# A change to a kernel

A Trainium2 kernel in raw Bass. Each change is traced through the code before it is run; then its result is given, and at the end why.

## The inputs

From the reference program:

~~~python
kernel_name = 'mk_metaformer_d1_conv_nchw256_r4_5e6be4'
~~~

The reference program's inputs, by name, type and shape:

~~~text
x: float32 [8, 64, 16, 16]
L0_conv_w_qkv: float32 [192, 64]
L0_conv_w_dw: float32 [192, 1, 5, 5]
L0_conv_w_pw: float32 [24, 8, 8]
L0_conv_w_proj: float32 [64, 128]
L0_conv_bn_gamma: float32 [64]
L0_conv_bn_beta: float32 [64]
L0_conv_bn_mean: float32 [64]
L0_conv_bn_var: float32 [64]
L0_ffn_Wg: float32 [64, 8]
L0_ffn_bg: float32 [8]
L0_ffn_W1: float32 [8, 64, 256]
L0_ffn_b1: float32 [8, 256]
L0_ffn_W2: float32 [8, 256, 64]
L0_ffn_b2: float32 [8, 64]
~~~

## The kernel

This version passes the check below. Parts that the changes do not touch are left out, as marked.

~~~python
from contextlib import ExitStack
import concourse.bass as bass
from concourse import mybir
import numpy as np
F32 = mybir.dt.float32
F32R = mybir.dt.float32r
ALU = mybir.AluOpType
ACT = mybir.ActivationFunctionType
AX = mybir.AxisListType
B, C, H, W = 8, 64, 16, 16
N = H * W
G, I = 24, 8
QKV = G * I
DY = DX = 5
PAD = DY // 2
HEADS = 16
HD = HEADS * I
HH = HD // 2
KW = HH + 1
NW = HD + HEADS
E, HID, KC = 8, 256, 2
PAIRS = B // 2
PARTS = 2
OF_PART = PAIRS // PARTS
TILES = 4
PT = TILES * 128
LN_C_EPS, LN_T_EPS, BN_EPS, ATT_EPS = 1e-6, 1e-5, 1e-5, 1e-15
C_HEAD = 0
C_PAR = C_HEAD + HEADS
C_IOTA = C_PAR + 2
C_OWN = C_IOTA + E
C_BEFORE = C_OWN + 1
C_END = C_BEFORE + 1
LOW = 64
SPAN = 11
BLOCK = 4
SHIFTS = 8
LATE_SIZE = 4608
# ... lines 39 to 51 left out
def build(nc, x, w_qkv, w_dw, w_pw, w_proj, vectors, wg, w1, b1, w2, b2, consts, select, out):
    ctx = ExitStack()
    with ctx:
        def sb(name, shape, dt=F32):
            return ctx.enter_context(nc.sbuf_tensor(name, shape, dt))
        def sem(name):
            return ctx.enter_context(nc.semaphore(name))
        X = sb("X", [128, 4 * N])
        CEN = sb("CEN", [128, 128])
        IDT = sb("IDT", [128, 128])
        CST = sb("CST", [128, C_END])
        SEL = sb("SEL", [DX * I, SPAN * I])
        WD = sb("WD", [DX * I, G * DY])
        PW = sb("PW", [128, G, I])
        WQ = sb("WQ", [128, QKV])
        WQC = sb("WQC", [128, QKV])
        WARM = sb("WARM", [128, 128])
        WP = sb("WP", [128, C])
        VEC = sb("VEC", [128, 4 * C + E])
        WG = sb("WG", [128, E])
# ... lines 72 to 75 left out
        INV = sb("INV", [128, 2, C])
        BIAS = sb("BIAS", [128, C])
        HALF = sb("HALF", [128, C])
        EULER = sb("EULER", [128, 16])
        EPS1 = sb("EPS1", [128, 1])
        WPS = sb("WPS", [128, 2, C])
        WPM = sb("WPM", [128, 1])
        WGS = sb("WGS", [128, 2, E], F32R)
        WT = sb("WT", [2 * OF_PART * E, PARTS, N])
        W1H, W1L = sb("W1H", [128, E * HID], F32R), sb("W1L", [128, E * HID], F32R)
        PWQ = sb("PWQ", [128, 3, 2, I])
        RS = sb("RS", [128, SHIFTS, 2 * 3 * DY])
        BANDS = sb("BANDS", [128, 3 * 2 * DY, SHIFTS * I])
        SUM = sb("SUM", [128, 64])
        LATE = sb("LATE", [128, LATE_SIZE])
        XP = sb("XP", [128, 4 * N])
        WY = sb("WY", [128, 4, N])
        STATS = sb("STATS", [128, 16, 6])
        VAR1 = sb("VAR1", [128, 4, 16])
        DEV1 = sb("DEV1", [128, 16])
        NWT = sb("NWT", [128, 3, 16])
        R1 = sb("R1", [128, 8, 2])
        MS = sb("MS", [128, 16, 3 * HD])
        MSQ = sb("MSQ", [128, PAIRS, 3, 8, BLOCK, I])
        HEADWISE = sb("HEADWISE", [128, 3 * 2 * 640 + 2 * 4 * 512])
        QP = HEADWISE[:, 0:3840].rearrange("p (q g s j t) -> p q g s j t", q=3, g=2, s=PAIRS, j=5)
        CV = HEADWISE[:, 3840:].rearrange("p (n r t) -> p n r t", n=2, r=4)
        XB = sb("XB", [128, 2, 16, C])
        XBM = sb("XBM", [128, 16])
        SQ2 = sb("SQ2", [128, 2, TILES, C + 1])
        KR = sb("KR", [128, PAIRS, 4, HD])
        VM = sb("VM", [128, PAIRS, 2, 4, 2, KW])
        KV = sb("KV", [128, 2, 2, NW])
        DEN = sb("DEN", [128, 2, TILES, HEADS])
        SM = sb("SM", [128, PAIRS, 2, TILES])
        XS = sb("XS", [128, PAIRS, PT], F32R)
        PLACE = sb("PLACE", [128, 16, E], mybir.dt.uint32)
        GAP = sb("GAP", [128, 5, 16])
        WDN = sb("WDN", [128, 2, PAIRS, 2, E])
        taken = [0]
        def late(*dims):
            first = taken[0]
            taken[0] += int(np.prod(dims))
            assert taken[0] <= LATE_SIZE
            names = " ".join("abcde"[:len(dims)])
            return LATE[:, first:taken[0]].rearrange(f"p ({names}) -> p {names}", **dict(zip("abcde", dims)))
        HRING, IN_MS = 16, 12
        SIZE_H, SIZE_W = (HRING - IN_MS) * PT, 2 * E * N
        hidden_more = HEADWISE[:, 0:SIZE_H].rearrange("p (a b) -> p a b", b=PT)
        WB = HEADWISE[:, SIZE_H:SIZE_H + SIZE_W].rearrange("p (a b c) -> p a b c", a=2, b=E)
        X2 = HEADWISE[:, SIZE_H + SIZE_W:SIZE_H + SIZE_W + 8 * 2 * C].rearrange("p (a b c) -> p a b c", a=8, b=2)
        XC2 = HEADWISE[:, SIZE_H + SIZE_W + 8 * 2 * C:SIZE_H + SIZE_W + 12 * 2 * C].rearrange("p (a b c) -> p a b c", a=2, c=C)
        QT = late(2, 2, N)
        ATT = late(2, TILES, HD)
        ATTT = late(2, PT)
        XHL = late(2, TILES, 2, C)
        LOGITS = late(16, E)
        LARGEST = late(16, E)
        ONEHOT = late(2, 16, E)
        def hidden(n):
            slot = n % HRING
            return MS[:, :, :].rearrange("p j c -> p (j c)")[:, PT * slot:PT * slot + PT] if slot < IN_MS \
                else hidden_more[:, slot - IN_MS, :]
        WH = W1[:, 0:2 * PT].rearrange("p (k t) -> p k t", k=2)
        outs = XP[:, :].rearrange("p (s n) -> p s n", s=PAIRS)
        PAR = CST[:, C_PAR:C_PAR + 2]
        PS = ctx.enter_context(nc.psum_tensor("PS", [128, 8, 512], F32))
        SOFTMAX_PARTS = slice(0, OF_PART * TILES), slice(OF_PART * TILES, PAIRS * TILES)
        STATS_BANKS, WQC_BANK, WARM_BANK = (0, 1, 6, 2), 7, 7
        WARM_UPS, WARM_UPS_BEFORE_QKV, WARM_UPS_BEFORE_CONV, TILE_BANKS = 3, 6, 4, (7, 5)
        RS_BANK = 3
        XT_BANKS = (5, 1)
        QKV_BANKS = (0, 1), (2, 6), (3, 4), (5, 7)
        TURNED_BANKS = (0, 1), (2, 6), (3, 4)
        CONV_BANKS = (5, 7, 0, 1), (6, 2, 3, 4)
        BACK_BANKS, BACK_Q_BANKS = (0, 7, 5, 1), (3, 4)
        CHAIN_BANK = (6, 0, 2, 4)
        H_FEW, H_MANY, FEW = (6, 7), (0, 1, 6, 7), 6
        Y_BANKS, LAST_Y_BANKS = (2, 3, 4), (2, 3, 4, 5, 6, 7, 0, 1)
        TOKEN_BANK = 5
        GATE_BANKS = 1, 4
        QUAD = 4
        WEIGHTED, ADDED_BY_POOL = 6, 4
        x_in, dw_in = [sem("x_in_0"), sem("x_in_1")], sem("dw_in")
        cst_in, sel_in, pw_in, wq_in = sem("cst_in"), sem("sel_in"), sem("pw_in"), sem("wq_in")
        ones_made, ident_made, centre_made = sem("ones_made"), sem("ident_made"), sem("centre_made")
# ... lines 162 to 165 left out
        pwq_made, zeros_set = sem("pwq_made"), sem("zeros_set")
        rs_ready, rs_copied = sem("rs_ready"), sem("rs_copied")
        tokens_up, stats_done = sem("tokens_up"), sem("stats_done")
        wqc_ready, wqc_copied = sem("wqc_ready"), sem("wqc_copied")
        xp_v, xp_s, xp_p = sem("xp_v"), sem("xp_s"), sem("xp_p")
        var_ready, dev1_ready, r1_ready = sem("var_ready"), sem("dev1_ready"), sem("r1_ready")
        qkv_ready, scaled_v, scaled_s = sem("qkv_ready"), sem("scaled_v"), sem("scaled_s")
        heads_turned, qp_v, qp_s = sem("heads_turned"), sem("qp_v"), sem("qp_s")
        band_p, conv_ready, cv_v, cv_s = sem("band_p"), sem("conv_ready"), sem("cv_v"), sem("cv_s")
        back_turned, q_turned, q_first, q_v, q_s = sem("back_turned"), sem("q_turned"), sem("q_first"), sem("q_v"), sem("q_s")
        xt_ready, xb_ready = sem("xt_ready"), sem("xb_ready")
        bn_guarded, inv_ready, wps_ready = sem("bn_guarded"), sem("inv_ready"), sem("wps_ready")
        w_high, w_low = sem("w_high"), sem("w_low")
        ones_set, k_first, v_first = sem("ones_set"), sem("k_first"), sem("v_first")
        second_by_v, second_by_s, sum_made = sem("second_by_v"), sem("second_by_s"), sem("sum_made")
        sq2_wanted, sq2_ready = sem("sq2_wanted"), sem("sq2_ready")
        v2_ready, r2_ready = sem("v2_ready"), sem("r2_ready")
        xh_ready, hi_ready = sem("xh_ready"), sem("hi_ready")
        a_filled, a_read = ([sem(f"a_{k}{s}") for s in range(PAIRS)] for k in ("filled", "read"))
        b_filled, b_read = ([sem(f"b_{k}{s}") for s in range(PAIRS)] for k in ("filled", "read"))
        A_KV, A_NUM, A_ATTT, A_XT = 1, 2, 3, 4
        B_QT, B_NUM, B_PROJ = 1, 2, 3
        gate_ready, gate_read = sem("gate_ready"), sem("gate_read")
        gap_ready, exp_ready, wdn_ready = sem("gap_ready"), sem("exp_ready"), sem("wdn_ready")
# ... lines 190 to 195 left out
        def in_token_order(k, first, last):
            pixels = slice(first, last)
            return (XP[:, 512 * k:512 * k + 512].rearrange("p (r q t) -> p r q t", q=4, r=4)[:, pixels],
                    X[:, 512 * k:512 * k + 512].rearrange("p (t q r) -> p r q t", q=4, r=4)[:, pixels])
        def pixel(j, rows):
            return XP[rows, 128 * j:128 * j + 128]
        def qkv_heads(j, h):
            pair, xr = divmod(j, 4)
            return (MSQ[:, 2 * h + pair, :, :, (xr + 2) % 4, :].rearrange("p q h i -> p h q i"),
                    PS[:, QKV_BANKS[j // 2][h], QKV * (j % 2):QKV * (j % 2) + QKV]
                    .rearrange("p (h q i) -> p h q i", q=3, i=I))
        def first_half(s, q):
            return MSQ[:, s, q].rearrange("p h x i -> p x h i")
        def h_bank(n):
            return H_FEW[n % 2] if n < FEW else H_MANY[(n - FEW) % 4]
        def h_before(n):
            return max((m for m in range(n) if h_bank(m) == h_bank(n)), default=None)
        def second_half(s, kind):
            return PS[:, BACK_BANKS[s], :].rearrange("p (x k c) -> p k x c", k=2, x=4)[:, kind]
        def second_of_q(s):
            half, k = divmod(s, 2)
            return PS[:, BACK_Q_BANKS[k], 256 * half:256 * half + 256].rearrange("p (x c) -> p x c", x=4)
        def head_columns(n, g):
            return PS[:, TURNED_BANKS[n][g], :].rearrange("p (s t) -> p s t", s=PAIRS)
        def blocks(n, g, first):
            return QP[:, 2 - n, g, :, first:first + 4, :].rearrange("p s j t -> p s (j t)")
        def masked_v(s, b):
            return (VM[:, s, 0, :, b, 0:HH].rearrange("p x (h i) -> p x h i", h=8), first_half(s, 2), PAR[:, b:b + 1])
        def y_part(s, e):
            bank, at = (LAST_Y_BANKS[min(e, WEIGHTED)], 0) if s == PAIRS - 1 else (Y_BANKS[(E * s + e) // 2 % 3], N * (e % 2))
            return bank, at, at + N
        def band_factors(q, g):
            return (BANDS[:, DY * (2 * q + g):DY * (2 * q + g) + DY, :]
                    .rearrange("p d (x o) -> p d x o", o=I),
                    RS[:, :, 3 * DY * g + DY * q:3 * DY * g + DY * q + DY].rearrange("p x d -> p d x").unsqueeze(3)
                    .broadcast_to([128, DY, SHIFTS, I]),
                    PWQ[:, q, g, :].unsqueeze(1).unsqueeze(1).broadcast_to([128, DY, SHIFTS, I]))
        spread = nc.dram_tensor("spread_dram", (PAIRS, 2 * E, N), F32, kind="Internal").ap()
        block = ctx.enter_context(nc.Block())
        @block.sync
        def _(sp):
# ... lines 237 to 251 left out
            for h in range(2):
                sp.dma_start(B2[C * h:C * h + C, :], b2).then_inc(b2_in, 16)
            def write_weights(part):
                sp.wait_ge(wt_read, part + 1)
                sp.dma_start(spread[OF_PART * part:OF_PART * (part + 1)].rearrange("s r n -> (s r) n"),
                             WT[:, part, :]).then_inc(wt_out, 16)
                sp.wait_ge(wt_out, 16 * (part + 1))
            def spread_weights(s):
                if s >= 2:
# ... lines 261 to 268 left out
            def spread_over_hidden():
                sp.wait_ge(w_low, 3)
                for k in range(2):
                    sp.dma_start(WH[:, k, :].rearrange("p (b n) -> p b n", b=2),
                                 spread[PAIRS - 1].rearrange("(b e) n -> e b n", b=2)[WEIGHTED + k].unsqueeze(0)
                                 .broadcast_to([128, 2, N])).then_inc(wh_in, 16)
            def store(s):
                sp.wait_ge(out_ready, s + 1)
                sp.dma_start(out[2 * s:2 * s + 2].rearrange("b c y x -> (b c) (y x)"), outs[:, s, :]).then_inc(stored, 16)
# ... lines 278 to 290 left out
        def _(pool):
            pool.memset(WARM[:, :], 0.0).then_inc(warm_set, 1)
            pool.memset(IDT[:, :], 1.0).then_inc(ones_made, 1)
            pool.wait_ge(ones_made, 1)
            pool.affine_select(out=IDT[:, :], in_=IDT[:, :], pattern=[[1, 128]], compare_op=ALU.is_equal, fill=0.0,
                               base=0, channel_multiplier=-1).then_inc(ident_made, 1)
            pool.memset(CEN[:, :], 0.0).then_inc(ones_made, 1)
            pool.wait_ge(ones_made, 2)
# ... lines 299 to 301 left out
            pool.wait_ge(ones_made, 4)
            pool.affine_select(out=CEN[:, :], in_=CEN[:, :], pattern=[[1, 128]], compare_op=ALU.not_equal,
                               fill=1.0 - 1.0 / C, base=0, channel_multiplier=-1).then_inc(centre_made, 1)
            pool.memset(EPS1[:, :], LN_C_EPS).then_inc(pads_set, 1)
            pool.memset(HALF[:, :], -0.5).then_inc(pads_set, 1)
            pool.memset(EULER[:, :], float(np.e)).then_inc(pads_set, 1)
            pool.memset(SQ2[:, :, :, C:C + 1], LN_T_EPS).then_inc(pads_set, 1)
            pool.memset(KV[:, :, :, :], 0.0).then_inc(pads_set, 1)
            pool.wait_ge(pads_set, 5)
            pool.wait_ge(ident_made, 1)
            pool.tensor_tensor(SUM[:, :], IDT[:, 0:64], IDT[:, 64:128], ALU.add).then_inc(sum_made, 1)
            for k in range(2):
                pool.wait_ge(x_in[k], 16)
                pool.tensor_copy(*in_token_order(k, 2 - k, 3 - k)).then_inc(xp_p, 1)
            pool.memset(QP[:, :, :, :, 4, :].rearrange("p q g s t -> p (q g s) t"), 0.0).then_inc(zeros_set, 1)
            pool.wait_ge(cst_in, 16)
            pool.tensor_copy(VM[:, :, :, :, :, HH].rearrange("p s h r b -> p (s h r) b"),
                             PAR.unsqueeze(1).broadcast_to([128, 8 * PAIRS, 2])).then_inc(ones_set, 1)
            pool.wait_ge(pw_in, 16)
            pool.wait_ge(ones_set, 1)
# ... lines 322 to 331 left out
            pool.wait_ge(vec_in, 16)
            pool.tensor_scalar(INV[:, 0, :], VEC[:, 3 * C:4 * C], BN_EPS, None, ALU.add).then_inc(bn_guarded, 1)
            pool.wait_ge(bn_guarded, 1)
            pool.tensor_tensor(INV[:, 1, 0:C // 2], INV[:, 0, 0:C // 2], HALF[:, 0:C // 2], ALU.pow).then_inc(inv_ready, 1)
# ... lines 336 to 338 left out
            for s in range(PAIRS):
                for x in (0, 2):
                    pool.tensor_copy(MS[:, 4 * s + x:4 * s + x + 2, 0:HH].rearrange("p x (h i) -> p x h i", h=8),
                                     first_half(s, 0)[:, 2 - x:4 - x]).then_inc(q_first, 1)
            def deviation(s):
                pool.wait_ge(v2_ready, s + 1)
                pool.tensor_tensor(SM[:, s, 1, :], SM[:, s, 0, :], HALF[:, 0:TILES], ALU.pow).then_inc(r2_ready, 1)
            def exponential(part):
                tiles = SOFTMAX_PARTS[part]
                pool.wait_ge(gap_ready, part + 1)
                pool.tensor_tensor(GAP[:, 1, tiles], EULER[:, tiles], GAP[:, 0, tiles], ALU.pow).then_inc(exp_ready, 1)
            deviation(0)
# ... lines 351 to 357 left out
            for e in range(ADDED_BY_POOL):
                pool.wait_ge(y_read, E * s + e + 1)
                if e >= 1:
                    pool.wait_ge(added, e)
                pool.tensor_tensor(outs[:, s, :], outs[:, s, :], WY[:, e % 4, :], ALU.add).then_inc(added, 1)
        @block.scalar
        def _(act):
# ... lines 365 to 367 left out
            act.wait_ge(x_in[0], 16)
            act.activation(*in_token_order(0, 3, 4), ACT.Copy).then_inc(xp_s, 1)
            act.wait_ge(x_in[1], 16)
            act.activation(*in_token_order(1, 2, 4), ACT.Copy).then_inc(xp_s, 1)
            def scale_qkv(j, h):
                act.wait_ge(qkv_ready, j // 2 + 1)
                to, of = qkv_heads(j, h)
                act.activation(to, of, ACT.Copy, scale=R1[:, j, h:h + 1]).then_inc(scaled_s, 1)
            def copy_rs():
                act.wait_ge(rs_ready, 1)
                act.activation(RS[:, :, :].rearrange("p x d -> p (x d)"), PS[:, RS_BANK, 0:SHIFTS * 2 * 3 * DY], ACT.Copy)\
                    .then_inc(rs_copied, 1)
            act.wait_ge(wqc_ready, 1)
            act.activation(WQC[:, :], PS[:, WQC_BANK, 0:QKV], ACT.Copy).then_inc(wqc_copied, 1)
            copy_rs()
            act.wait_ge(var_ready, 1)
# ... lines 384 to 388 left out
            def place_own(n, g):
                act.wait_ge(heads_turned, 2 * n + g + 1)
                act.activation(blocks(n, g, 0), head_columns(n, g), ACT.Copy, scale=CST[:, C_OWN:C_OWN + 1]).then_inc(qp_s, 1)
            def take_conv(n):
                for r in (2, 3):
                    act.wait_ge(conv_ready, 4 * n + r + 1)
                    act.activation(CV[:, n, r, :], PS[:, CONV_BANKS[n][r], :], ACT.Copy).then_inc(cv_s, 1)
            def split_high():
                act.preload_act_table(ACT.Gelu)
                act.wait_ge(w1_in, 64)
                act.activation(W1H[:, :], W1[:, :], ACT.Copy).then_inc(w_high, 1)
                act.activation(WGS[:, 0, :], WG[:, :], ACT.Copy).then_inc(w_high, 1)
            def first_k(s):
                act.activation(KR[:, s, :, 0:HH].rearrange("p x (h i) -> p x h i", h=8), first_half(s, 1), ACT.Relu)\
                    .then_inc(k_first, 1)
            def second_heads(s):
                act.wait_ge(back_turned, s + 1)
                for b in range(2):
                    act.activation(VM[:, s, 1, :, b, 0:HH], second_half(s, 0), ACT.Copy, scale=PAR[:, b:b + 1])
                act.activation(KR[:, s, :, HH:HD], second_half(s, 1), ACT.Relu).then_inc(second_by_s, 1)
            act.wait_ge(cst_in, 16)
            for n in range(3):
                place_own(n, 0)
                place_own(n, 1)
            act.wait_ge(scaled_v, 8)
            act.wait_ge(scaled_s, 8)
            for s in range(PAIRS):
                first_k(s)
            split_high()
            take_conv(0)
            second_heads(2)
            second_heads(3)
            take_conv(1)
            def relu_qt(s):
                act.wait_ge(b_filled[s], B_QT)
                if s >= 2:
                    act.wait_ge(b_filled[s - 2], B_NUM)
                for b in range(2):
                    i = act.activation(
                        QT[:, s % 2, b, :].rearrange("p (y q r) -> p r q y", q=4, r=4),
                        PS[:, CHAIN_BANK[s] + 1, :].rearrange("p (r q b y) -> p b r q y", r=4, q=4, b=2)[:, b],
                        ACT.Relu)
                i.then_inc(b_read[s], 1)
            def copy_attt(s):
                act.wait_ge(a_filled[s], A_ATTT)
                if s >= 2:
                    act.wait_ge(b_filled[s - 2], B_PROJ)
                act.activation(ATTT[:, s % 2, :], PS[:, CHAIN_BANK[s], :], ACT.Copy).then_inc(a_read[s], 1)
            def square_xc(s):
                act.wait_ge(sq2_wanted, s + 1)
                if s >= 2:
                    act.wait_ge(v2_ready, s - 1)
                act.activation(SQ2[:, s % 2, :, 0:C], XC2[:, s % 2], ACT.Square, scale=C ** -0.5).then_inc(sq2_ready, 1)
            def copy_xs(s):
                act.wait_ge(a_filled[s], A_XT)
                act.activation(XS[:, s, :], PS[:, CHAIN_BANK[s], :], ACT.Copy).then_inc(a_read[s], 1)
            def read_tokens(s):
                act.wait_ge(turned, s + 1)
                if s % OF_PART == 0:
                    act.activation(WT[:, s // OF_PART, :], PS[0:2 * OF_PART * E, TOKEN_BANK, N:2 * N], ACT.Copy)\
                        .then_inc(wt_read, 1)
                act.activation(outs[:, s, :], PS[:, TOKEN_BANK, 0:N], ACT.Copy).then_inc(tokens_read, 1)
            def gelu(s, e):
                for k in range(KC * e, KC * e + KC):
                    n = KC * E * s + k
                    act.wait_ge(h_ready, n + 1)
                    if n >= HRING:
                        act.wait_ge(w2_done, (n - HRING) // KC + 1)
                    act.activation(hidden(n), PS[:, h_bank(n), :], ACT.Gelu, bias=B1[:, k:k + 1]).then_inc(gelu_done, 1)
            act.wait_ge(b1_in, 16)
            def second_q(s):
                act.wait_ge(q_turned, s % 2 + 1)
                act.activation(MS[:, 4 * s:4 * s + 4, HH:HD], second_of_q(s), ACT.Copy).then_inc(q_s, 1)
            second_q(0)
            second_q(2)
            relu_qt(0)
            relu_qt(1)
            copy_attt(0)
            relu_qt(2)
            relu_qt(3)
            square_xc(0)
            copy_attt(1)
            copy_attt(2)
            square_xc(1)
# ... lines 473 to 498 left out
        def _(dve):
            chain = [0]
            def link(i):
                chain[0] += 1
                i.then_inc(v_chain, 1)
                dve.wait_ge(v_chain, chain[0])
            def order_tokens(k):
                dve.wait_ge(x_in[k], 16)
                dve.tensor_copy(*in_token_order(k, 0, 2 - k)).then_inc(xp_v, 1)
            def statistics(k):
                for jp in (2 * k, 2 * k + 1):
                    dve.wait_ge(tokens_up, jp + 1)
                    for n in range(4):
                        i = dve.bn_stats(STATS[:, 4 * jp + n, :], PS[:, STATS_BANKS[jp], C * n:C * n + C])
                i.then_inc(stats_done, 1)
# ... lines 514 to 522 left out
            dve.scalar_tensor_tensor(out=VAR1[:, 3, :], in0=VAR1[:, 1, :], scalar=1.0 / C, in1=VAR1[:, 2, :],
                                     op0=ALU.mult, op1=ALU.add).then_inc(var_ready, 1)
            dve.wait_ge(var_ready, 1)
            dve.wait_ge(dev1_ready, 1)
# ... lines 527 to 531 left out
            dve.scalar_tensor_tensor(out=R1[:, :, :].rearrange("p j h -> p (j h)"), in0=NWT[:, 2, :], scalar=1.5,
                                     in1=NWT[:, 0, :], op0=ALU.add, op1=ALU.mult).then_inc(r1_ready, 1)
            dve.wait_ge(r1_ready, 1)
            def scale_qkv(j):
                dve.wait_ge(qkv_ready, j // 2 + 1)
                to, of = qkv_heads(j, 0)
                dve.tensor_scalar(to, of, R1[:, j, 0:1], None, ALU.mult).then_inc(scaled_v, 1)
            for j in range(8):
                scale_qkv(j)
            def place_before(n, g):
                dve.wait_ge(qp_s, 2 * n + g + 1)
                dve.wait_ge(zeros_set, 1)
                dve.scalar_tensor_tensor(out=blocks(n, g, 1), in0=head_columns(n, g), scalar=CST[:, C_BEFORE:C_BEFORE + 1],
                                         in1=blocks(n, g, 1), op0=ALU.mult, op1=ALU.add).then_inc(qp_v, 1)
            def take_conv(n):
                for r in (0, 1):
                    dve.wait_ge(conv_ready, 4 * n + r + 1)
                    dve.tensor_copy(CV[:, n, r, :], PS[:, CONV_BANKS[n][r], :]).then_inc(cv_v, 1)
            def split_low(part):
                cols = slice(E * HID // 2 * part, E * HID // 2 * (part + 1))
                dve.tensor_tensor(W1L[:, cols], W1[:, cols], W1H[:, cols].bitcast(F32), ALU.subtract).then_inc(w_low, 1)
            def first_v(s):
                for b in range(2):
                    dve.tensor_scalar(*masked_v(s, b), None, ALU.mult).then_inc(v_first, 1)
            def second_heads(s):
                dve.wait_ge(back_turned, s + 1)
                for b in range(2):
                    dve.tensor_scalar(VM[:, s, 1, :, b, 0:HH], second_half(s, 0), PAR[:, b:b + 1], None, ALU.mult)
                dve.tensor_scalar(KR[:, s, :, HH:HD], second_half(s, 1), 0.0, None, ALU.max).then_inc(second_by_v, 1)
            def second_q(s):
                dve.wait_ge(q_turned, s % 2 + 1)
                dve.tensor_copy(MS[:, 4 * s:4 * s + 4, HH:HD], second_of_q(s)).then_inc(q_v, 1)
            def normalisation():
                dve.wait_ge(inv_ready, 2)
                dve.wait_ge(vec_in, 16)
                dve.wait_ge(wp_in, 16)
                link(dve.tensor_tensor(INV[:, 0, :], INV[:, 1, :], VEC[:, 0:C], ALU.mult))
                link(dve.tensor_tensor(BIAS[:, :], VEC[:, 2 * C:3 * C], INV[:, 0, :], ALU.mult))
                link(dve.tensor_tensor(BIAS[:, :], VEC[:, C:2 * C], BIAS[:, :], ALU.subtract))
                link(dve.tensor_tensor(WPS[:, 0, :], WP[:, :], INV[:, 0, :], ALU.mult))
                link(dve.tensor_reduce(WPM[:, :], WPS[:, 0, :], AX.X, ALU.add))
                dve.scalar_tensor_tensor(out=WPS[:, 1, :], in0=WPM[:, :].broadcast_to([128, C]), scalar=-1.0 / C,
                                         in1=WPS[:, 0, :], op0=ALU.mult, op1=ALU.add).then_inc(wps_ready, 1)
            def residual():
                for k in range(2):
                    dve.wait_ge(xt_ready, k + 1)
                    i = dve.tensor_tensor(
                        XB[:, 0, :, :].rearrange("p (h t) c -> p t h c", h=2)[:, 4 * k:4 * k + 4],
                        PS[:, XT_BANKS[k], :].rearrange("p (t h c) -> p t h c", t=4, h=2),
                        BIAS[:, :].unsqueeze(1).unsqueeze(1).broadcast_to([128, 4, 2, C]), ALU.add)
                    i.then_inc(xb_ready, 1)
            def centred_residual():
                dve.wait_ge(xb_ready, 2)
                link(dve.tensor_reduce(XBM[:, :], XB[:, 0, :, :], AX.X, ALU.add))
                link(dve.scalar_tensor_tensor(out=XB[:, 1, :, :], in0=XBM[:, :].unsqueeze(2).broadcast_to([128, 16, C]),
                                              scalar=-1.0 / C, in1=XB[:, 0, :, :], op0=ALU.mult, op1=ALU.add))
# ... lines 588 to 590 left out
                place_before(n, 1)
            dve.wait_ge(scaled_s, 8)
            for s in range(PAIRS):
                first_v(s)
            dve.wait_ge(w_high, 2)
            split_low(0)
            split_low(1)
            dve.tensor_tensor(WGS[:, 1, :], WG[:, :], WGS[:, 0, :].bitcast(F32), ALU.subtract).then_inc(w_low, 1)
            take_conv(0)
            second_heads(0)
            second_heads(1)
            normalisation()
            take_conv(1)
            residual()
            def read_kv(s):
                dve.wait_ge(a_filled[s], A_KV)
                if s >= 2:
                    dve.wait_ge(b_filled[s - 2], B_NUM)
                kv = PS[:, CHAIN_BANK[s], 0:2 * KW].rearrange("p (b v) -> p b v", b=2)
                own = CST[:, C_HEAD:C_HEAD + HEADS].unsqueeze(1)
                for half in range(2):
                    rows, heads = slice(HH * half, HH * half + HH), slice(8 * half, 8 * half + 8)
                    dve.tensor_tensor(KV[rows, s % 2, :, rows].rearrange("p b (h v) -> p b h v", v=I),
                                      kv[rows, :, 0:HH].rearrange("p b (h v) -> p b h v", v=I),
                                      own[rows, :, heads].unsqueeze(3).broadcast_to([HH, 2, 8, I]), ALU.mult)
                dve.tensor_tensor(KV[:, s % 2, :, HD:NW], kv[:, :, HH:KW].broadcast_to([128, 2, HEADS]),
                                  own.broadcast_to([128, 2, HEADS]), ALU.mult).then_inc(a_read[s], 1)
            def attend(s):
                dve.wait_ge(a_filled[s], A_NUM)
                dve.wait_ge(b_filled[s], B_NUM)
                nd = PS[:, CHAIN_BANK[s]:CHAIN_BANK[s] + 2, 0:2 * NW].rearrange("p k (t v) -> p k t v", t=2)
                link(dve.tensor_scalar(DEN[:, 0, :, :].rearrange("p (k t) h -> p k t h", k=2), nd[:, :, :, HD:NW],
                                       ATT_EPS, None, ALU.add))
                link(dve.reciprocal(DEN[:, 1, :, :].rearrange("p t h -> p (t h)"),
                                    DEN[:, 0, :, :].rearrange("p t h -> p (t h)")))
                if s >= 2:
                    dve.wait_ge(a_filled[s - 2], A_ATTT)
                for k, read in enumerate((a_read[s], b_read[s])):
                    dve.tensor_tensor(
                        ATT[:, s % 2, 2 * k:2 * k + 2, :].rearrange("p t (h v) -> p t h v", v=I),
                        nd[:, k, :, 0:HD].rearrange("p t (h v) -> p t h v", v=I),
                        DEN[:, 1, 2 * k:2 * k + 2, :].unsqueeze(3).broadcast_to([128, 2, HEADS, I]), ALU.mult)\
                        .then_inc(read, 1)
            def projected(s):
                return PS[:, CHAIN_BANK[s] + 1, :].rearrange("p (t k c) -> p k t c", t=TILES, k=2)
            def centre(s):
                dve.wait_ge(b_filled[s], B_PROJ)
                if s >= 2:
                    dve.wait_ge(xh_ready, s - 1)
                dve.tensor_tensor(XC2[:, s % 2], projected(s)[:, 1], XB[:, 1, TILES * s:TILES * s + TILES, :], ALU.add)\
                    .then_inc(sq2_wanted, 1)
            def whole(s):
                dve.tensor_tensor(X2[:, 2 * s:2 * s + 2].rearrange("p h b c -> p b h c"),
                                  projected(s)[:, 0].rearrange("p (b h) c -> p b h c", b=2),
                                  XB[:, 0, TILES * s:TILES * s + TILES, :].rearrange("p (b h) c -> p b h c", b=2),
                                  ALU.add).then_inc(b_read[s], 1)
            def variance(s):
                dve.wait_ge(sq2_ready, s + 1)
                dve.tensor_reduce(SM[:, s, 0, :], SQ2[:, s % 2], AX.X, ALU.add).then_inc(v2_ready, 1)
            def scale(s):
                dve.wait_ge(r2_ready, s + 1)
                dve.wait_ge(sq2_wanted, s + 1)
                if s >= 2:
                    dve.wait_ge(a_filled[s - 2], A_XT)
                dve.tensor_tensor(XHL[:, s % 2, :, 0, :].bitcast(F32R), XC2[:, s % 2],
                                  SM[:, s, 1, :].unsqueeze(2).broadcast_to([128, TILES, C]), ALU.mult).then_inc(hi_ready, 1)
            def low(s):
                dve.wait_ge(hi_ready, s + 1)
                for t in range(TILES):
                    i = dve.scalar_tensor_tensor(out=XHL[:, s % 2, t, 1, :].bitcast(F32R), in0=XC2[:, s % 2, t],
                                                 scalar=SM[:, s, 1, t:t + 1], in1=XHL[:, s % 2, t, 0, :],
                                                 op0=ALU.mult, op1=ALU.subtract)
                i.then_inc(xh_ready, 1)
            def read_gates(part):
                tiles = SOFTMAX_PARTS[part]
                count = tiles.stop - tiles.start
                dve.wait_ge(gate_ready, part + 1)
                logits = LOGITS[:, tiles, :]
                of = PS[:, GATE_BANKS[part], 0:2 * E * count].rearrange("p (t k e) -> p k t e", k=2, e=E)
                link(dve.tensor_tensor(logits, of[:, 0], VEC[:, 4 * C:4 * C + E].unsqueeze(1)
                                       .broadcast_to([128, count, E]), ALU.add))
                dve.tensor_tensor(logits, of[:, 1], logits, ALU.add).then_inc(gate_read, 1)
                dve.wait_ge(gate_read, part + 1)
            def gaps(part):
                tiles = SOFTMAX_PARTS[part]
                for t in range(tiles.start, tiles.stop):
                    i = dve.max(LARGEST[:, t, :], LOGITS[:, t, :])
                link(i)
                dve.tensor_tensor(GAP[:, 0, tiles], LARGEST[:, tiles, 1], LARGEST[:, tiles, 0],
                                  ALU.subtract).then_inc(gap_ready, 1)
            def places(part):
                tiles = SOFTMAX_PARTS[part]
                for t in range(tiles.start, tiles.stop):
# ... lines 684 to 690 left out
            def softmax(part):
# ... lines 692 to 694 left out
                def wide(v):
                    return v.unsqueeze(2).broadcast_to([128, tiles.stop - tiles.start, E])
                dve.wait_ge(exp_ready, part + 1)
                link(dve.tensor_scalar(dn, ex, 1.0, None, ALU.add))
                link(dve.reciprocal(q1, dn))
# ... lines 700 to 716 left out
                def weigh(e):
                    bank, at, end = y_part(s, e)
                    dve.scalar_tensor_tensor(out=WY[:, e % 4, :], in0=PS[:, bank, at:end],
                                             scalar=B2[:, e:e + 1], in1=WB[:, s % 2, e, :], op0=ALU.add, op1=ALU.mult)\
                        .then_inc(y_read, 1)
# ... lines 722 to 733 left out
            def weigh_hidden(e):
                dve.wait_ge(wh_in, 32)
                for k in range(KC):
                    n = KC * (E * (PAIRS - 1) + e) + k
                    dve.wait_ge(gelu_done, n + 1)
                    i = dve.tensor_tensor(hidden(n), hidden(n), WH[:, e - WEIGHTED, :], ALU.mult)
                i.then_inc(weighted, 1)
# ... lines 741 to 763 left out
            def finish():
                s = PAIRS - 1
                dve.wait_ge(added, ADDED_BY_POOL)
                for e in range(ADDED_BY_POOL, WEIGHTED):
                    dve.wait_ge(y_read, E * s + e + 1)
                    link(dve.tensor_tensor(outs[:, s, :], outs[:, s, :], WY[:, e % 4, :], ALU.add))
                dve.wait_ge(w2_done, E * PAIRS)
                bank, at, end = y_part(s, WEIGHTED)
                dve.tensor_tensor(outs[:, s, :], PS[:, bank, at:end], outs[:, s, :], ALU.add).then_inc(out_ready, 1)
            second_q(1)
            second_q(3)
            read_kv(0)
            centred_residual()
            read_kv(1)
            attend(0)
            read_kv(2)
            attend(1)
            centre(0)
            whole(0)
            variance(0)
            attend(2)
# ... lines 785 to 824 left out
        def _(pe):
            def mm(bank, cols, lhsT, rhs, start, stop, parts=128):
                return pe.matmul(PS[0:parts, bank, cols[0]:cols[1]], lhsT, rhs, start=start, stop=stop)
            pe.wait_ge(warm_set, 1)
            def warm_up(count, bank):
                for _ in range(count):
                    mm(bank, (0, 128), WARM[:, :], WARM[:, :], True, True)
# ... lines 832 to 852 left out
            def centre_weights():
                pe.wait_ge(centre_made, 1)
                pe.wait_ge(wq_in, 32)
                mm(WQC_BANK, (0, QKV), CEN[:, :], WQ[:, :], True, True).then_inc(wqc_ready, 1)
            def rs():
                pe.wait_ge(sel_in, 16)
# ... lines 859 to 866 left out
            def qkv(jp):
                for j in (2 * jp, 2 * jp + 1):
                    for h in (0, 1) if j % 2 == 0 else (1, 0):
                        rows = slice(C * h, C * h + C)
                        i = mm(QKV_BANKS[jp][h], (QKV * (j % 2), QKV * (j % 2) + QKV),
                               pixel(j, rows), WQC[rows, :], True, True)
                i.then_inc(qkv_ready, 1)
            pe.wait_ge(ident_made, 1)
            turn_tokens(0)
            warm_up(1, WARM_BANK)
# ... lines 877 to 887 left out
            def turn_heads(n, pairs, last):
                for g in range(2):
                    for s in pairs:
                        i = pe.transpose(PS[:, TURNED_BANKS[n][g], 128 * s:128 * s + 128],
                                         MSQ[:, s, 2 - n, 4 * g:4 * g + 4].rearrange("p h x i -> p (h x i)"), IDT[:, :])
                    if last:
                        i.then_inc(heads_turned, 1)
            def turn_back():
                pe.wait_ge(cv_v, 2)
                pe.wait_ge(cv_s, 2)
                for s in range(PAIRS):
                    for r in range(4):
                        i = pe.transpose(PS[:, BACK_BANKS[s], :].rearrange("p (x k r o) -> p r k x o", x=4, k=4, r=4)[:, r],
                                         CV[:, 0, r, 128 * s:128 * s + 128], IDT[:, :])
                    i.then_inc(back_turned, 1)
            def turn_back_q():
                pe.wait_ge(cv_v, 4)
                pe.wait_ge(cv_s, 4)
                pe.wait_ge(sum_made, 1)
                for k in range(2):
                    for half in range(2):
                        s = 2 * half + k
                        for r in range(4):
                            i = pe.matmul(PS[:, BACK_Q_BANKS[k], 256 * half:256 * half + 256]
                                          .rearrange("p (x g r o) -> p r g x o", x=4, g=2, r=4)[:, r],
                                          CV[:, 1, r, 128 * s:128 * s + 128], SUM[:, :], start=True, stop=True)
                    i.then_inc(q_turned, 1)
            def turn_input():
                for t in range(8):
                    i = pe.transpose(PS[:, XT_BANKS[t // 4], 128 * (t % 4):128 * (t % 4) + 128],
                                     X[:, 128 * t:128 * t + 128], IDT[:, :])
                    if t % 4 == 3:
                        i.then_inc(xt_ready, 1)
            LINES = (PAD, 0, 1, 3, 4)
            def tap(n, r, c, q, g, after, dy, first, last):
                y0, y1 = max(0, PAD - dy), min(H, H + PAD - dy)
                rows = slice(32 * r, 32 * r + 32)
                at = BLOCK * I * (1 - after)
                return pe.matmul(
                    PS[32 * c:32 * c + 32, CONV_BANKS[n][r], :].rearrange("p (t y) -> p t y", y=H)[:, :, y0:y1],
                    BANDS[rows, DY * (2 * q + g) + dy, at:at + BLOCK * I],
                    QP[rows, q, g, :, after:after + 4, :].rearrange("p s j (b y) -> p s (j b) y", b=2)
                    [:, :, :, y0 + dy - PAD:y1 + dy - PAD], start=first, stop=last)
            def conv_vk():
                taps = [(after, dy) for dy in LINES for after in (0, 1)]
                pe.wait_ge(band_p, 4)
                pe.wait_ge(qp_v, 2)
                for m in (0, 1):
                    for r in range(4):
                        for c in (0, 1):
                            tap(0, r, c, 2, c, *taps[m], m == 0, False)
                pe.wait_ge(qp_v, 4)
                for m in (0, 1):
                    for r in range(4):
                        for c in (2, 3):
                            tap(0, r, c, 1, c - 2, *taps[m], m == 0, False)
                for m in range(2, len(taps)):
                    for r in range(4):
                        for c in range(4):
                            i = tap(0, r, c, 2 - c // 2, c % 2, *taps[m], False, m == len(taps) - 1)
                        if m == len(taps) - 1:
                            i.then_inc(conv_ready, 1)
            def conv_q():
                pe.wait_ge(band_p, 6)
                pe.wait_ge(qp_v, 6)
                for m, dy in enumerate(LINES):
                    if m == 2:
                        turn_back()
                    for r in range(4):
                        for c in range(4):
                            i = tap(1, r, c, 0, c % 2, c // 2, dy, m == 0, m == DY - 1)
                        if m == DY - 1:
                            i.then_inc(conv_ready, 1)
            pe.wait_ge(scaled_v, 4)
            pe.wait_ge(scaled_s, 4)
            turn_heads(0, (0, 2), False)
            turn_heads(1, (0, 2), False)
            pe.wait_ge(scaled_v, 8)
            pe.wait_ge(scaled_s, 8)
            turn_heads(0, (1, 3), True)
            turn_heads(1, (1, 3), True)
            turn_heads(2, range(PAIRS), True)
            warm_up(WARM_UPS_BEFORE_CONV, TILE_BANKS[1])
            conv_vk()
            conv_q()
            pe.wait_ge(second_by_s, 2)
            turn_input()
            def kv(s):
                pe.wait_ge(k_first, PAIRS)
                pe.wait_ge(v_first, 2 * PAIRS)
                pe.wait_ge(ones_set, 1)
                if s < 2:
                    pe.wait_ge(second_by_v, s + 1)
                else:
                    pe.wait_ge(second_by_s, s - 1)
                if s == 0:
                    pe.wait_ge(cv_v, 3)
                for r in range(4):
                    for half in (0, 1) if r % 2 == 0 else (1, 0):
                        rows = slice(HH * half, HH * half + HH)
                        i = pe.matmul(PS[rows, CHAIN_BANK[s], 0:2 * KW], KR[:, s, r, rows],
                                      VM[:, s, half, r].rearrange("p b v -> p (b v)"), start=r == 0, stop=r == 3)
                i.then_inc(a_filled[s], 1)
            def qt(s):
                pe.wait_ge(q_first, 2 * PAIRS)
                pe.wait_ge(q_v if s % 2 else q_s, s // 2 + 1)
                for r in range(4):
                    i = pe.transpose(PS[:, CHAIN_BANK[s] + 1, 128 * r:128 * r + 128], MS[:, 4 * s + r, 0:HD], IDT[:, :])
                i.then_inc(b_filled[s], 1)
            def num(s):
                pe.wait_ge(a_read[s], A_KV)
                pe.wait_ge(b_read[s], B_QT)
                for t in range(TILES):
                    i = mm(CHAIN_BANK[s] + t // 2, (NW * (t % 2), NW * (t % 2) + NW),
                           QT[:, s % 2, t // 2, 128 * (t % 2):128 * (t % 2) + 128], KV[:, s % 2, t // 2, :], True, True)
                    if t == 1:
                        i.then_inc(a_filled[s], 1)
                i.then_inc(b_filled[s], 1)
            def attt(s):
                pe.wait_ge(a_read[s], A_NUM)
                pe.wait_ge(b_read[s], B_NUM)
                for t in range(TILES):
                    i = pe.transpose(PS[:, CHAIN_BANK[s], 128 * t:128 * t + 128], ATT[:, s % 2, t, :], IDT[:, :])
                i.then_inc(a_filled[s], 1)
# ... lines 1012 to 1018 left out
            def xt(s):
                pe.wait_ge(xh_ready, s + 1)
                for t in range(TILES):
                    i = pe.transpose(PS[:, CHAIN_BANK[s], 128 * t:128 * t + 128],
                                     XHL[:, s % 2, t].rearrange("p k c -> p (k c)"), IDT[:, :])
                i.then_inc(a_filled[s], 1)
            def gate(part):
                pairs = range(OF_PART * part, OF_PART * (part + 1))
                for s in pairs:
# ... lines 1028 to 1087 left out
                if s == PAIRS - 1 and e >= WEIGHTED:
                    pe.wait_ge(weighted, e - WEIGHTED + 1)
                    begins, ends = e == WEIGHTED, e == E - 1
                for k, b in ((0, 0), (0, 1), (1, 1), (1, 0)):
                    i = pe.matmul(PS[C * b:C * b + C, bank, at:end],
                                  W2[:, KC * e + k, :], hidden(KC * (E * s + e) + k)[:, N * b:N * b + N],
                                  start=begins and k == 0, stop=ends and k == KC - 1)
                i.then_inc(w2_done, 1)
            kv(0)
            turn_back_q()
            kv(1)
            qt(0)
            pe.wait_ge(xb_ready, 2)
            qt(1)
            num(0)
            kv(2)
            num(1)
            attt(0)
            qt(2)
            qt(3)
            proj(0)
# ... lines 1109 to 1157 left out
def kernel(x, L0_conv_w_qkv, L0_conv_w_dw, L0_conv_w_pw, L0_conv_w_proj, L0_conv_bn_gamma, L0_conv_bn_beta,
# ... lines 1159 to 1161 left out
    def a(v):
        return np.asarray(v)
# ... lines 1164 to 1183 left out
    args = [nc.dram_tensor(k, v.shape, mybir.dt.from_np(v.dtype), kind="ExternalInput").ap() for k, v in arrays.items()]
    args.append(nc.dram_tensor("out_0_dram", (B, C, H, W), F32, kind="ExternalOutput").ap())
# ... lines 1186 to 1189 left out
~~~

## The check

Each version is built for the chip and then run in the instruction-level simulator with its race detector on. The run must end, and the outputs must be finite and agree with the reference within bounds. A version can fail by a data race, a semaphore race, a deadlock, NaN or inf, wrong values, a read of memory that it has not written, or a refusal by the build. The simulator fills memory that was never written with NaN and refuses most reads of bytes that still belong to an earlier tile.

## Change 1, to the kernel above

~~~diff
--- before.py
+++ after.py
@@ -86,7 +86,6 @@
         PWQ = sb("PWQ", [128, 3, 2, I])
         RS = sb("RS", [128, SHIFTS, 2 * 3 * DY])
         BANDS = sb("BANDS", [128, 3 * 2 * DY, SHIFTS * I])
-        SUM = sb("SUM", [128, 64])
         LATE = sb("LATE", [128, LATE_SIZE])
         XP = sb("XP", [128, 4 * N])
         WY = sb("WY", [128, 4, N])
@@ -148,7 +147,7 @@
         QKV_BANKS = (0, 1), (2, 6), (3, 4), (5, 7)
         TURNED_BANKS = (0, 1), (2, 6), (3, 4)
         CONV_BANKS = (5, 7, 0, 1), (6, 2, 3, 4)
-        BACK_BANKS, BACK_Q_BANKS = (0, 7, 5, 1), (3, 4)
+        BACK_BANKS, BACK_Q_BANKS = (0, 7, 5, 1), (3, 4, 2, 5)
         CHAIN_BANK = (6, 0, 2, 4)
         H_FEW, H_MANY, FEW = (6, 7), (0, 1, 6, 7), 6
         Y_BANKS, LAST_Y_BANKS = (2, 3, 4), (2, 3, 4, 5, 6, 7, 0, 1)
@@ -172,12 +171,12 @@
         qkv_ready, scaled_v, scaled_s = sem("qkv_ready"), sem("scaled_v"), sem("scaled_s")
         heads_turned, qp_v, qp_s = sem("heads_turned"), sem("qp_v"), sem("qp_s")
         band_p, conv_ready, cv_v, cv_s = sem("band_p"), sem("conv_ready"), sem("cv_v"), sem("cv_s")
-        back_turned, q_turned, q_first, q_v, q_s = sem("back_turned"), sem("q_turned"), sem("q_first"), sem("q_v"), sem("q_s")
+        back_turned, q_turned, q_first, q_added = sem("back_turned"), sem("q_turned"), sem("q_first"), sem("q_added")
         xt_ready, xb_ready = sem("xt_ready"), sem("xb_ready")
         bn_guarded, inv_ready, wps_ready = sem("bn_guarded"), sem("inv_ready"), sem("wps_ready")
         w_high, w_low = sem("w_high"), sem("w_low")
         ones_set, k_first, v_first = sem("ones_set"), sem("k_first"), sem("v_first")
-        second_by_v, second_by_s, sum_made = sem("second_by_v"), sem("second_by_s"), sem("sum_made")
+        second_by_v, second_by_s = sem("second_by_v"), sem("second_by_s")
         sq2_wanted, sq2_ready = sem("sq2_wanted"), sem("sq2_ready")
         v2_ready, r2_ready = sem("v2_ready"), sem("r2_ready")
         xh_ready, hi_ready = sem("xh_ready"), sem("hi_ready")
@@ -213,8 +212,8 @@
         def second_half(s, kind):
             return PS[:, BACK_BANKS[s], :].rearrange("p (x k c) -> p k x c", k=2, x=4)[:, kind]
         def second_of_q(s):
-            half, k = divmod(s, 2)
-            return PS[:, BACK_Q_BANKS[k], 256 * half:256 * half + 256].rearrange("p (x c) -> p x c", x=4)
+            parts = PS[:, BACK_Q_BANKS[s], :].rearrange("p (x k c) -> p k x c", k=2, x=4)
+            return MS[:, 4 * s:4 * s + 4, HH:HD], parts[:, 0], parts[:, 1]
         def head_columns(n, g):
             return PS[:, TURNED_BANKS[n][g], :].rearrange("p (s t) -> p s t", s=PAIRS)
         def blocks(n, g, first):
@@ -308,8 +307,6 @@
             pool.memset(SQ2[:, :, :, C:C + 1], LN_T_EPS).then_inc(pads_set, 1)
             pool.memset(KV[:, :, :, :], 0.0).then_inc(pads_set, 1)
             pool.wait_ge(pads_set, 5)
-            pool.wait_ge(ident_made, 1)
-            pool.tensor_tensor(SUM[:, :], IDT[:, 0:64], IDT[:, 64:128], ALU.add).then_inc(sum_made, 1)
             for k in range(2):
                 pool.wait_ge(x_in[k], 16)
                 pool.tensor_copy(*in_token_order(k, 2 - k, 3 - k)).then_inc(xp_p, 1)
@@ -416,9 +413,10 @@
                 first_k(s)
             split_high()
             take_conv(0)
+            take_conv(1)
             second_heads(2)
             second_heads(3)
-            take_conv(1)
+            second_heads(1)
             def relu_qt(s):
                 act.wait_ge(b_filled[s], B_QT)
                 if s >= 2:
@@ -456,11 +454,6 @@
                         act.wait_ge(w2_done, (n - HRING) // KC + 1)
                     act.activation(hidden(n), PS[:, h_bank(n), :], ACT.Gelu, bias=B1[:, k:k + 1]).then_inc(gelu_done, 1)
             act.wait_ge(b1_in, 16)
-            def second_q(s):
-                act.wait_ge(q_turned, s % 2 + 1)
-                act.activation(MS[:, 4 * s:4 * s + 4, HH:HD], second_of_q(s), ACT.Copy).then_inc(q_s, 1)
-            second_q(0)
-            second_q(2)
             relu_qt(0)
             relu_qt(1)
             copy_attt(0)
@@ -559,8 +552,8 @@
                     dve.tensor_scalar(VM[:, s, 1, :, b, 0:HH], second_half(s, 0), PAR[:, b:b + 1], None, ALU.mult)
                 dve.tensor_scalar(KR[:, s, :, HH:HD], second_half(s, 1), 0.0, None, ALU.max).then_inc(second_by_v, 1)
             def second_q(s):
-                dve.wait_ge(q_turned, s % 2 + 1)
-                dve.tensor_copy(MS[:, 4 * s:4 * s + 4, HH:HD], second_of_q(s)).then_inc(q_v, 1)
+                dve.wait_ge(q_turned, s + 1)
+                dve.tensor_tensor(*second_of_q(s), ALU.add).then_inc(q_added, 1)
             def normalisation():
                 dve.wait_ge(inv_ready, 2)
                 dve.wait_ge(vec_in, 16)
@@ -597,10 +590,9 @@
             split_low(1)
             dve.tensor_tensor(WGS[:, 1, :], WG[:, :], WGS[:, 0, :].bitcast(F32), ALU.subtract).then_inc(w_low, 1)
             take_conv(0)
-            second_heads(0)
-            second_heads(1)
             normalisation()
             take_conv(1)
+            second_heads(0)
             residual()
             def read_kv(s):
                 dve.wait_ge(a_filled[s], A_KV)
@@ -770,9 +762,11 @@
                 dve.wait_ge(w2_done, E * PAIRS)
                 bank, at, end = y_part(s, WEIGHTED)
                 dve.tensor_tensor(outs[:, s, :], PS[:, bank, at:end], outs[:, s, :], ALU.add).then_inc(out_ready, 1)
+            second_q(0)
             second_q(1)
+            read_kv(0)
+            second_q(2)
             second_q(3)
-            read_kv(0)
             centred_residual()
             read_kv(1)
             attend(0)
@@ -903,14 +897,12 @@
             def turn_back_q():
                 pe.wait_ge(cv_v, 4)
                 pe.wait_ge(cv_s, 4)
-                pe.wait_ge(sum_made, 1)
-                for k in range(2):
-                    for half in range(2):
-                        s = 2 * half + k
-                        for r in range(4):
-                            i = pe.matmul(PS[:, BACK_Q_BANKS[k], 256 * half:256 * half + 256]
-                                          .rearrange("p (x g r o) -> p r g x o", x=4, g=2, r=4)[:, r],
-                                          CV[:, 1, r, 128 * s:128 * s + 128], SUM[:, :], start=True, stop=True)
+                for s in range(PAIRS):
+                    if s == PAIRS - 1:
+                        pe.wait_ge(xb_ready, 1)
+                    for r in range(4):
+                        i = pe.transpose(PS[:, BACK_Q_BANKS[s], :].rearrange("p (x k r o) -> p r k x o", x=4, k=4, r=4)[:, r],
+                                         CV[:, 1, r, 128 * s:128 * s + 128], IDT[:, :])
                     i.then_inc(q_turned, 1)
             def turn_input():
                 for t in range(8):
@@ -951,8 +943,6 @@
                 pe.wait_ge(band_p, 6)
                 pe.wait_ge(qp_v, 6)
                 for m, dy in enumerate(LINES):
-                    if m == 2:
-                        turn_back()
                     for r in range(4):
                         for c in range(4):
                             i = tap(1, r, c, 0, c % 2, c // 2, dy, m == 0, m == DY - 1)
@@ -970,18 +960,18 @@
             warm_up(WARM_UPS_BEFORE_CONV, TILE_BANKS[1])
             conv_vk()
             conv_q()
+            turn_back()
             pe.wait_ge(second_by_s, 2)
             turn_input()
+            turn_back_q()
             def kv(s):
                 pe.wait_ge(k_first, PAIRS)
                 pe.wait_ge(v_first, 2 * PAIRS)
                 pe.wait_ge(ones_set, 1)
-                if s < 2:
-                    pe.wait_ge(second_by_v, s + 1)
+                if s == 0:
+                    pe.wait_ge(second_by_v, 1)
                 else:
-                    pe.wait_ge(second_by_s, s - 1)
-                if s == 0:
-                    pe.wait_ge(cv_v, 3)
+                    pe.wait_ge(second_by_s, (3, 1, 2)[s - 1])
                 for r in range(4):
                     for half in (0, 1) if r % 2 == 0 else (1, 0):
                         rows = slice(HH * half, HH * half + HH)
@@ -990,7 +980,7 @@
                 i.then_inc(a_filled[s], 1)
             def qt(s):
                 pe.wait_ge(q_first, 2 * PAIRS)
-                pe.wait_ge(q_v if s % 2 else q_s, s // 2 + 1)
+                pe.wait_ge(q_added, s + 1)
                 for r in range(4):
                     i = pe.transpose(PS[:, CHAIN_BANK[s] + 1, 128 * r:128 * r + 128], MS[:, 4 * s + r, 0:HD], IDT[:, :])
                 i.then_inc(b_filled[s], 1)
@@ -1094,9 +1084,8 @@
                                   start=begins and k == 0, stop=ends and k == KC - 1)
                 i.then_inc(w2_done, 1)
             kv(0)
-            turn_back_q()
+            qt(0)
             kv(1)
-            qt(0)
             pe.wait_ge(xb_ready, 2)
             qt(1)
             num(0)
~~~

### Trace

1. Hunks in diff order:
- `SUM`, a 256-byte buffer per partition, is dropped.
- `BACK_Q_BANKS` goes from `(3, 4)` to `(3, 4, 2, 5)`, one bank per pair.
- `q_v`, `q_s` and `sum_made` go, and `q_added` comes.
- `second_of_q(s)` now returns the MS output and two PSUM halves of bank `BACK_Q_BANKS[s]`.
- Pool loses the `ident_made` wait and the SUM add.
- Scalar runs `take_conv(1)` before `second_heads(2)` and `(3)`, gains `second_heads(1)`, and loses its `second_q`.
- Vector's `second_q` becomes an add over all four pairs. It keeps only `second_heads(0)`, moved after `take_conv(1)`. `second_q(2)` and `(3)` follow `read_kv(0)`.
- TensorE: `turn_back_q` uses transposes, with an `xb_ready` wait at s=3. `turn_back` moves after `conv_q`, and `turn_back_q` after `turn_input`.
- `kv` and `qt` waits change, and `qt(0)` moves ahead of `kv(1)`.

2. Removed names. `SUM` was read only by the old `turn_back_q`, and `sum_made` was waited on there; both uses go. `q_v` and `q_s` were waited on only in `qt`, which now reads `pe.wait_ge(q_added, s + 1)`. `IDT` is still guarded on TensorE by `pe.wait_ge(ident_made, 1)`. Nothing printed is left dangling.

3. Shapes of the transposes. The output view `"p (x k r o) -> p r k x o"` with x=4, k=4, r=4 over 512 columns gives o=8, so `[:, r]` is 4·4·8 = 128 columns. The input is `CV[:, 1, r, 128*s:128*s+128]`, 128 by 128. Reading splits into x=4, k=2, c=64: the two halves of the four k blocks are (k=0,1) and (k=2,3). `conv_q` puts `after = c // 2` in column group c, so adding the halves sums the two `after` parts. The old SUM, IDT columns 0..63 plus 64..127, did the same sum. The arithmetic is right. The output `MS[:, 4s:4s+4, HH:HD]` is 4 by 64, matching.

4. Operand legality of `dve.tensor_tensor(*second_of_q(s), ALU.add)`: both inputs are PSUM views of one bank. The Trainium skill's PSUM page says a VectorE instruction may take at most one tensor input from PSUM, and that with two the second reads as zeros and no error is reported. This is a real fault on the chip: `MS` would get only the first half. The page describes silent behaviour rather than a refusal, so whether the build stops here is not established by it. `read_gates` takes its two PSUM terms in two separate instructions.

5. Banks of `turn_back`, 0, 7, 5, 1: do they clash with `conv_q`? `CONV_BANKS[1]` is (6, 2, 3, 4), disjoint. The `CONV_BANKS[0]` contents are read by `take_conv(0)`, closed by `pe.wait_ge(cv_v, 2)` and `pe.wait_ge(cv_s, 2)`.

6. Banks of `turn_back_q`: 3, 4, 2 for s=0..2 hold `conv_q` output until `cv_v` 4 and `cv_s` 4, both waited. Bank 5 for s=3 holds `turn_input` tokens 0..3, read by `residual` k=0, which increments `xb_ready` to 1; `pe.wait_ge(xb_ready, 1)` orders it. `turn_input` overwrites banks 5 and 1, which hold pairs 2 and 3 of `turn_back`. Scalar's two `second_heads` raise `second_by_s` to 2, and that is waited on first.

7. Deadlock? Scalar reaches `second_heads(2)` after `take_conv(1)`, which needs `conv_ready` 8. `conv_q` no longer contains `turn_back`, so this needs nothing that Scalar does after `place_own`. `second_heads` needs `back_turned` 3, 4 and 2, and `turn_back` needs only `cv_*` at 2. Vector does `take_conv(1)`, `second_heads(0)` at `back_turned` 1, then `residual` on `xt_ready`. TensorE's s=3 transpose waits for `xb_ready` 1, which `residual` gives. Vector's `second_q(0)` and `(1)` need `q_turned` 1 and 2, then `read_kv(0)` needs `kv(0)`. `kv(0)` needs `second_by_v` 1. `qt(0)` needs `q_added` 1, given before `read_kv(0)`. No cycle appears in the printed lines.

8. `kv` counts: Scalar increments `second_by_s` in the order 2, 3, 1, giving 1, 2, 3. The tuple `(3, 1, 2)[s - 1]` gives kv(1)→3, kv(2)→1, kv(3)→2. Correct. `kv(0)` writes bank 6; its Vector reader is closed by `cv_v` 4 in `turn_back_q`, earlier on the same engine. `kv(1)` writes bank 0, read by Vector's `second_heads(0)`, closed by `second_by_v` 1. `kv(2)` writes bank 2, holding q of pair 2. It follows `num(0)`, which needs `a_read[0]` from `read_kv(0)`; that does not itself cover `second_q(2)`. However, `num(1)`'s predecessors do not help either, since `kv(2)` comes before `num(1)`. `num(0)` also waits `b_read[0]`, from Scalar's `relu_qt(0)`, which does not wait for Vector's `second_q(2)`.

9. So bank 2 is a second candidate: does anything before `kv(2)` wait for `q_added` 3? `qt(1)` waits `q_added` 2 only, and `xb_ready` 2 precedes `second_q(0)`. Vector issues `second_q(2)` after `read_kv(0)`, so `a_read[0]` does not cover it. `kv(2)` can write bank 2 while Vector reads it: unordered.

10. `qt(0)` writes `CHAIN_BANK[0] + 1` = bank 7. `BACK_BANKS[1]` is 7 as well: pair 1 of `turn_back`. Its reader is now Scalar's `second_heads(1)`: two `VM` activations and one `KR` activation, signalled as `second_by_s` 3. What TensorE has waited on before `qt(0)`: `second_by_s` 2, `cv_*` 4, `xb_ready` 1, `k_first`, `v_first`, `ones_set`, `second_by_v` 1, `q_first` 8, `q_added` 1. The Scalar count 2 comes from `second_heads(3)`, issued before `second_heads(1)`. `q_added` 1 comes from Vector, which waits for nothing of `second_heads(1)`. Only `kv(1)` waits for 3, and it now comes after `qt(0)`. Formerly `kv(1)` preceded `qt(0)` and covered bank 7.

11. Pool's `q_first` copies read `MSQ`; some of the waits before them are left out, but Pool cannot read PSUM and the printed lines link it to no `second_by_s`. The skill's PSUM page says a TensorE write against a ScalarE read in one bank and quadrant is a collision, unarbitrated.

12. Weighing: the bank 7 overlap (`qt(0)` against `second_heads(1)`) lacks an ordering edge on every schedule and is met before bank 2's (`kv(2)` against `second_q(2)`). The two-PSUM add is a further fault, whose alternative outcome would be a refusal at build. The forecast is a data race on PSUM.

Verdict before the run: it fails with a data race (chance of passing: 4 in 100).

### Result

The version was refused by the build.

~~~text
AssertionError: tensor_tensor: in0 and in1 cannot both be in PSUM; an instruction reads at most one non-scalar input from PSUM (copy one to SBUF first)
  line 1175, in kernel: build(nc, *args)
  line 491, in build: @block.vector
  line 765, in _: second_q(0)
  line 556, in second_q: dve.tensor_tensor(*second_of_q(s), ALU.add).then_inc(q_added, 1)
~~~

## Trying a fix

Step 4 names it: `second_q(0)` passes both halves of one `BACK_Q_BANKS` bank as `in0` and `in1`. Vector must stage one half in `MS` and wait before adding the other. The races of steps 9 and 10 need `q_added` 3 before `kv(2)` and `second_by_s` 3 before `qt(0)`.

~~~diff
--- before.py
+++ after.py
@@ -554,5 +554,7 @@
             def second_q(s):
                 dve.wait_ge(q_turned, s + 1)
-                dve.tensor_tensor(*second_of_q(s), ALU.add).then_inc(q_added, 1)
+                to, first, second = second_of_q(s)
+                link(dve.tensor_copy(to, first))
+                dve.tensor_tensor(to, second, to, ALU.add).then_inc(q_added, 1)
             def normalisation():
                 dve.wait_ge(inv_ready, 2)
@@ -973,4 +975,6 @@
                 else:
                     pe.wait_ge(second_by_s, (3, 1, 2)[s - 1])
+                if s == 2:
+                    pe.wait_ge(q_added, 3)
                 for r in range(4):
                     for half in (0, 1) if r % 2 == 0 else (1, 0):
@@ -982,4 +986,6 @@
                 pe.wait_ge(q_first, 2 * PAIRS)
                 pe.wait_ge(q_added, s + 1)
+                if s == 0:
+                    pe.wait_ge(second_by_s, 3)
                 for r in range(4):
                     i = pe.transpose(PS[:, CHAIN_BANK[s] + 1, 128 * r:128 * r + 128], MS[:, 4 * s + r, 0:HD], IDT[:, :])
~~~

Each Vector add now has one PSUM input, and `link` orders the copy before its in-place use. The new waits close banks 7 and 2. Neither closes a cycle: `second_heads(1)` needs only `back_turned` 2, and `second_q(2)` needs `q_turned` 3 and `read_kv(0)`, both served before `kv(2)`. No buffer grows. The remaining risk is a use of the moved banks or of `v_chain` in left-out lines, so a pass is likely. Chance of passing: 88 in 100.

The patched version passed the check.

The run confirms that the build takes the patch and the check finds no race or deadlock; it was not run on a chip. It cures the fault. No run tested the two waits alone. It gives up overlap of `qt(0)` with `second_heads(1)`, and `kv(2)` with `second_q(2)`. "Vector must stage" is too strong: Scalar could copy. "needs only `back_turned` 2" omits `second_heads(3)`, earlier on Scalar, which waits for 4.

## Why change 1 failed

A VectorE instruction takes at most one tensor input from PSUM, a limit that the Trainium skill's PSUM page states and the builder asserts. Before the change TensorE summed the two halves through `SUM`, and each `second_q` copied a single PSUM view, so neither took two tensor inputs from PSUM on VectorE. The patch still sums both halves, the second operand now being the partial sum in SBUF.

On a chip. The build refuses this version, so no program exists and nothing reaches a chip.

The trace in hindsight. Step 4 found the illegal pair but left open whether the build would refuse it, and step 12 then ranked the races first. The check lists "a refusal by the build" among its failures, and each version is built before it is run. An operand pair illegal from the memory of its two inputs alone should thus have outranked any race, which needs a program to run.

The page's silent second input was taken as leaving a refusal in doubt. What a chip does with such an instruction does not decide whether the builder emits it.

The bank 7 race of step 10 and the bank 2 race of steps 8 and 9 were never run, since the failing version was not built. By the printed lines both were real. The patched version orders both: `qt(0)` first waits for `second_by_s` 3, and `kv(2)` for `q_added` 3.

To carry over. When a change gives a VectorE instruction two tensor inputs, as the new `tensor_tensor` here, check the memory of both first. At most one may be in PSUM. The builder refused two PSUM views here, so rank that above any race found in the same version.
